# A change to a kernel

A Trainium2 kernel in raw Bass. Each change is traced through the code before it is run; then its result is given, and at the end why.

## The inputs

From the reference program:

~~~python
kernel_name = 'mk_decoder_preln_d2_seqx_r4_7cac3d'
~~~

The reference program's inputs, by name, type and shape:

~~~text
x: float32 [2, 1024, 256]
ctx_1024: float32 [2, 77, 256]
fside_BxSxS2_0: float32 [2, 1024, 77]
L0_attn_in_proj_w: float32 [1024, 256]
L0_attn_conv_w: float32 [512, 1, 4]
L0_attn_conv_b: float32 [512]
L0_attn_x_proj_w: float32 [48, 512]
L0_attn_dt_proj_w: float32 [512, 16]
L0_attn_dt_proj_b: float32 [512]
L0_attn_A_log: float32 [512, 16]
L0_attn_D: float32 [512]
L0_attn_out_proj_w: float32 [256, 512]
L0_xattn_Wq: float32 [256, 256]
L0_xattn_bq: float32 [256]
L0_xattn_Wk: float32 [256, 256]
L0_xattn_bk: float32 [256]
L0_xattn_Wv: float32 [256, 256]
L0_xattn_bv: float32 [256]
L0_xattn_Wo: float32 [256, 256]
L0_xattn_bo: float32 [256]
L0_xattn_distance_scaling: float32 []
L0_ffn_wg: float32 [256, 8]
L0_ffn_w1: float32 [8, 256, 1024]
L0_ffn_w2: float32 [8, 1024, 256]
L1_attn_ln1_g: float32 [256]
L1_attn_ln1_b: float32 [256]
L1_attn_ln2_g: float32 [256]
L1_attn_ln2_b: float32 [256]
L1_attn_ln3_g: float32 [256]
L1_attn_ln3_b: float32 [256]
L1_attn_w_pot: float32 [256, 2]
L1_attn_b_pot: float32 [2]
L1_attn_w_bk: float32 [2, 256]
L1_attn_b_bk: float32 [256]
L1_attn_w_qkv: float32 [256, 1536]
L1_attn_b_qkv: float32 [1536]
L1_attn_w_out: float32 [512, 256]
L1_attn_b_out: float32 [256]
L1_attn_w_ff1: float32 [256, 1024]
L1_attn_b_ff1: float32 [1024]
L1_attn_w_ff2: float32 [1024, 256]
L1_attn_b_ff2: float32 [256]
L1_xattn_Wq: float32 [256, 256]
L1_xattn_bq: float32 [256]
L1_xattn_Wk: float32 [256, 256]
L1_xattn_bk: float32 [256]
L1_xattn_Wv: float32 [256, 256]
L1_xattn_bv: float32 [256]
L1_xattn_Wo: float32 [256, 256]
L1_xattn_bo: float32 [256]
L1_ffn_gate_w: float32 [8, 256]
L1_ffn_w1: float32 [8, 1024, 256]
L1_ffn_w2: float32 [8, 256, 1024]
L1_ffn_w3: float32 [8, 1024, 256]
~~~

## The kernel

This version passes the check below. Parts that the changes do not touch are left out, as marked.

~~~python
from contextlib import ExitStack
import concourse.bass as bass
from concourse import mybir
from concourse.bass import ds
ALU = mybir.AluOpType
ACT = mybir.ActivationFunctionType
F32 = mybir.dt.float32
BF16 = mybir.dt.bfloat16
F32R = mybir.dt.float32r
U32 = mybir.dt.uint32
AX_X = mybir.AxisListType.X
P = 128
B, S, D = 2, 1024, 256
T = B * S
NT = T // P
# ... lines 16 to 20 left out
        self.eng, self.sem, self.n, self.base, self.k = eng, sem, 0, None, 0
# ... lines 22 to 27 left out
    def sync(self):
        if self.base is None:
            self.eng.wait_ge(self.sem, self.n)
        else:
            self.eng.wait_ge(self.sem, self.base + self.k)
# ... lines 33 to 40 left out
class LayerNorm:
    def __init__(self, g, ctx, name, src, dst, dstT, banks, gain=None, bias=None, split=None, stats=None, arrived=None):
# ... lines 43 to 45 left out
        sem = g.semaphores(name + "_")
# ... lines 47 to 53 left out
        self.given = stats is not None
        self.stats = stats if self.given else sb("stats", [P, NT, 6])
# ... lines 56 to 58 left out
    def dve(self, dve):
        ch = Chain(dve, self.chain)
        if not self.given:
            for t in range(NT):
                if self.arrived and t % 4 == 0:
                    dve.wait_ge(self.arrived[t // 4], 16)
                ch.add(dve.bn_stats(self.stats[:, t, :], self.src[:, t, :]))
        for t in range(NT):
            if not self.given:
                dve.wait_ge(self.chain, t + 1)
            ins = dve.bn_aggr(self.mv[:, t, :], self.stats[:, t, :])
# ... lines 70 to 97 left out
    def act_tile(self, act, t):
        act.wait_ge(self.tp_ready, t + 1)
        bank = self.banks[t % len(self.banks)]
# ... lines 101 to 106 left out
        else:
            for k in range(KD):
                ins = act.activation(self.dstT[:, k, t * P:(t + 1) * P], bank[:, k * P:(k + 1) * P], ACT.Identity,
                                     bias=self.bias[:, k:k + 1], scale=self.gain[:, k:k + 1])
# ... lines 111 to 114 left out
    def pe_tile(self, pe, t):
# ... lines 116 to 118 left out
        bank = self.banks[t % len(self.banks)]
        for k in range(KD):
            ins = pe.transpose(bank[:, k * P:(k + 1) * P], self.dst[:, t, k * P:(k + 1) * P], self.g.ident[:, :])
        ins.then_inc(self.tp_ready, 1)
def keep_busy(pe, bank, g, n):
    for _ in range(n):
        pe.transpose(bank[:, 0:P], g.ident[:, :], g.ident[:, :])
# ... lines 126 to 129 left out
class G:
# ... lines 131 to 138 left out
    def keep_stats(self, dve, stats, rows, updated, t):
        if t:
            dve.wait_ge(updated, t)
            dve.bn_stats(stats[:, t - 1, :], rows[:, t - 1, :])
# ... lines 143 to 146 left out
def same_place(nc, name, shape, dtype):
    with nc.sbuf_tensor(name, shape, dtype) as t:
        return t
def setup(g, ctx, a):
    nc = g.nc
    sb = lambda n, s, dt=F32: ctx.enter_context(nc.sbuf_tensor(n, s, dt))
    g.X = sb("X", [P, NT, D])
    g.XTr = same_place(nc, "XTr", [P, KD, T], F32R)
    g.XT = sb("XT", [P, KD, T])
    g.ident = sb("ident", [P, P])
    g.upper = sb("upper", [P, P])
    g.ones = sb("ones", [P, P])
    g.stats = sb("x_stats", [P, NT, 6])
    g.eps = sb("eps", [P, 2])
    g.ps = ctx.enter_context(nc.psum_tensor("ps", [P, 8, 512], F32))
    g.PS = [g.ps[:, i, :] for i in range(8)]
    const_chain = g.semaphores("s_")("const_chain")
    g.x_loaded = [nc.alloc_semaphore(name=f"x_loaded{j}") for j in range(NT // 4)]
    with nc.Block() as block:
        @block.sync
        def _(sp):
            for j in range(NT // 4):
                sp.dma_start(g.X[:, 4 * j:4 * j + 4, :], a["x"][:, 4 * j:4 * j + 4, :]).then_inc(g.x_loaded[j], 16)
        @block.gpsimd
        def _(pool):
            ch = Chain(pool, const_chain)
            ch.add(pool.memset(g.ident[:, :], 0.0))
# ... lines 174 to 177 left out
            ch.add(pool.affine_select(out=g.ident[:, :], in_=g.ident[:, :], compare_op=ALU.not_equal, fill=1.0,
# ... lines 179 to 181 left out
DI, NS, DC, R = 512, 16, 4, 16
# ... lines 183 to 186 left out
TC = W // P
# ... lines 188 to 192 left out
def at(steps, p):
    return [i for i, q in enumerate(steps) if q == p]
def mamba(g, a):
    nc = g.nc
    PS = g.PS
    with ExitStack() as ctx:
        sb = lambda n, s, dt=F32: ctx.enter_context(nc.sbuf_tensor(n, s, dt))
        sem = g.semaphores("m_")
# ... lines 201 to 209 left out
        XN = sb("m_XN", [P, TC, D])
# ... lines 211 to 218 left out
        BT = sb("BT", [P, 2, TC, NS])
# ... lines 220 to 252 left out
        with nc.Block() as block:
# ... lines 254 to 275 left out
            def _(pe):
# ... lines 277 to 282 left out
                def rows_to_columns(k, j):
                    out = bank(j, xt_ready, k * 2 + j + 1)
                    pe.wait_ge(xn_ready, k * TC + 2 * j + 2)
                    for t in range(2):
                        for kd in range(KD):
                            m = (t * KD + kd) * P
                            ins = pe.transpose(out[:, m:m + P], XN[:, 2 * j + t, kd * P:(kd + 1) * P], g.ident[:, :])
# ... lines 290 to 315 left out
                def transpose_b(k):
                    out = bank(1, bt_ready, k + 1)
                    pe.wait_ge(xp_ready, k + 1)
                    for t in range(TC):
                        ins = pe.transpose(out[:, t * NS:(t + 1) * NS], XP[0:NS, t * P:(t + 1) * P], g.ident[0:NS, 0:NS])
# ... lines 321 to 324 left out
                def transpose_dtx(k, c):
                    out = bank(dtx_bank(k, c), dtxt_ready, k * CI + c + 1)
                    pe.wait_ge(dtx_ready, k * CI + c + 1)
                    for t in range(TC):
                        ins = pe.transpose(out[:, t * P:(t + 1) * P], DTX[:, c, t * P:(t + 1) * P], g.ident[:, :])
# ... lines 330 to 337 left out
                def transpose_gated(k, t):
                    out = bank(t % 2, g_ready, k * TC + t + 1)
                    pe.wait_ge(y_used, k * TC + t + 1)
                    for c in range(CI):
                        ins = pe.transpose(out[:, c * P:(c + 1) * P], ZT[:, t, c * P:(c + 1) * P], g.ident[:, :])
# ... lines 343 to 355 left out
                def bring_u(G):
# ... lines 357 to 361 left out
                    for t in range(TC):
                        ins = pe.transpose(PS[4 + G % UR][:, t * P:(t + 1) * P], UT[:, n % 2, t, c * P:(c + 1) * P], g.ident[:, :])
                    ins.then_inc(u_ready, 1)
                def sum_up(G):
# ... lines 366 to 368 left out
                    for t in range(TC):
                        ins = pe.matmul(PS[t][:, c * P:(c + 1) * P], HC[:, G % YR, t * P:(t + 1) * P], g.ident[:, :],
# ... lines 371 to 429 left out
            def _(act):
# ... lines 431 to 438 left out
                def first_tap(c):
                    act.wait_ge(in_full, c + 1)
                    act.activation(DT[:, 0, c, :], PS[6 + c % 2][:, :], ACT.Identity, bias=conv_b[:, c:c + 1],
                                   scale=conv_w[:, c, DC - 1:DC]).then_inc(tap_ready, 1)
# ... lines 443 to 463 left out
                def magnitude(k, c):
# ... lines 465 to 467 left out
                    act.activation(EA[:, c, :], EA[:, c, :], ACT.Exp, scale=-1.0).then_inc(exp_ready, 1)
# ... lines 469 to 479 left out
                def times_b(N, t):
# ... lines 481 to 486 left out
                    act.activation(UT[:, N % 2, t, :], DTXT[:, k % 2, t, :], ACT.Copy,
                                   scale=BT[:, k % 2, t, n:n + 1]).then_inc(ut_ready, 1)
                def decay(G):
# ... lines 490 to 494 left out
                    act.activation(dA[:, G % AR, :], DT[:, k % 2, c, :], ACT.Exp, scale=nA[:, c, n:n + 1]).then_inc(da_ready, 1)
# ... lines 496 to 555 left out
            def _(dve):
                ch, fix = Chain(dve, conv_step), Chain(dve, corr_step)
                def statistics(lo, hi):
                    for t in range(lo, hi):
                        if t % 4 == 0:
                            dve.wait_ge(x_loaded[t // 4], 16)
                        dve.bn_stats(g.stats[:, t, :], g.X[:, t, :]).then_inc(stats_done, 1)
                    for t in range(lo, hi):
                        dve.wait_ge(stats_done, t + 1)
                        ins = dve.bn_aggr(mv[:, t, :], g.stats[:, t, :])
# ... lines 566 to 568 left out
                def normalize(k, t):
                    i = k * TC + t
                    dve.tensor_scalar(XN[:, t, :], g.X[:, i, :], mv[:, i, 0:1], rstd[:, i:i + 1],
# ... lines 572 to 622 left out
                def add_rows(k, j):
                    dve.wait_ge(o_full, k * 2 + j + 1)
                    rows = g.X[:, k * TC + 2 * j:k * TC + 2 * j + 2, :]
# ... lines 626 to 685 left out
            def _(pool):
# ... lines 687 to 721 left out
                for c in range(CI):
                    ins = pool.tensor_tensor(skip_diag[:, c, :], g.ident[:, :], skip[:, c:c + 1].to_broadcast([P, P]), ALU.mult)
# ... lines 724 to 726 left out
                def normalize(k, t):
# ... lines 728 to 731 left out
                    pool.tensor_scalar(XN[:, t, :], g.X[:, i, :], mv[:, i, 0:1], rstd[:, i:i + 1],
# ... lines 733 to 757 left out
def attention(g, a, pre, sparse):
    nc = g.nc
    ps, PS = g.ps, g.PS
    with ExitStack() as ctx:
        sb = lambda n, s, dt=F32: ctx.enter_context(nc.sbuf_tensor(pre + n, s, dt))
        sem = g.semaphores(pre)
# ... lines 764 to 778 left out
        if sparse:
            SC = sb("SC", [P, NT, NH, SK])
# ... lines 781 to 791 left out
            XN = SC[:, 0:4, :, :].rearrange("p a h s -> p (a h s)")[:, 0:NT * D].rearrange("p (t d) -> p t d", d=D)
        else:
            LB = sb("LB", [P, NT, SK])
            scaling = sb("scaling", [P, 2])
            SC = sb("SC", [P, 2, NH, SK])
            mx, sm, rs = sb("mx", [P, 2, NH]), sb("sm", [P, 2, NH]), sb("rs", [P, 2, NH])
            xn_room = sb("xn", [P, NT, D])
            XN = xn_room[:, :, :]
# ... lines 800 to 803 left out
        ln = LayerNorm(g, ctx, pre + "ln", g.X, XN, g.XT, PS[0:4], stats=g.x_stats)
# ... lines 805 to 824 left out
        with nc.Block() as block:
# ... lines 826 to 861 left out
            def _(pool):
# ... lines 863 to 878 left out
                for j in range(4):
                    rows = g.X[:, 4 * j:4 * j + 4, :]
# ... lines 881 to 885 left out
                def scale(n):
# ... lines 887 to 889 left out
                if sparse:
                    for k, (first, last) in enumerate(groups):
# ... lines 892 to 898 left out
                else:
                    for n in range(NT + 1):
                        if n < NT:
                            subtract(n)
                        if n >= 1:
                            scale(n - 1)
            @block.tensor
            def _(pe):
# ... lines 907 to 940 left out
                def transpose_weights(i):
# ... lines 942 to 944 left out
                    for h in range(2):
                        if before >= 0:
                            pe.wait_ge(pta_ready, 3 * before + h + 1)
                        for m in range(NCH - 1):
                            ins = pe.transpose(PS[room(i) + h][:, m * P:(m + 1) * P], weights[:, h * HW + m * P:h * HW + (m + 1) * P],
                                               g.ident[:, :])
# ... lines 951 to 953 left out
                    for h in range(2):
                        ins = pe.transpose(PS[room(i) + 2][0:LASTW, h * P:(h + 1) * P], weights[:, (h + 1) * HW - LASTW:(h + 1) * HW],
                                           g.ident[:, :])
# ... lines 957 to 975 left out
                def project(i):
                    out = PS[room(i) + 3][:, D:2 * D]
                    if i == 0:
                        pe.wait_ge(o_loaded, 32)
                        pe.wait_ge(bo_added, 4)
                    pe.wait_ge(otc_ready, i + 1)
                    if i < kept:
                        pe.matmul(out, g.ident[:, :], g.X[:, i, :], start=True, stop=False)
                    for h in range(2):
                        ins = pe.matmul(out, OT[:, i % 2, h * P:(h + 1) * P], wo[:, h, :],
                                        start=(h == 0 and i >= kept), stop=(h == 1))
                    ins.then_inc(o_ready, 1)
                for j in range(T // 512):
                    queries(j)
                    if j == 0:
                        pe.wait_ge(kbd_ready, 2 * B)
                        pe.wait_ge(vs_ready, B)
                        pe.wait_ge(ln.xt_ready, NT)
                        pe.wait_ge(q_used, KD)
                    if sparse:
                        if j >= 1:
                            pe.wait_ge(sc_copied, j)
                        scores(j)
                    elif j < 3:
                        if j >= 1:
                            pe.wait_ge(sc_used, j)
                        scores(j)
                pe.wait_ge(q_used, KD * (T // 512))
                if sparse:
                    for i in range(T // 512, NT):
                        if score_bank(i) == score_bank(i - 1):
                            pe.wait_ge(sc_copied, i)
                        else:
                            pe.wait_ge(sc_copied, i - 1)
                        scores(i)
                    pe.wait_ge(sc_copied, NT)
# ... lines 1012 to 1018 stand in the diff
                            if first <= n - 1 < last:
                                weigh_values(n - 1)
                            if first <= n - 2 < last:
                                project(n - 2)
                else:
                    for n in range(2, NT + 3):
                        if n >= 3:
                            weigh_values(n - 3)
                        if n + 1 < NT:
                            pe.wait_ge(sc_used, n + 1)
                            scores(n + 1)
                        if n >= 3:
                            project(n - 3)
                        if n - 2 < NT:
                            transpose_weights(n - 2)
            @block.scalar
            def _(act):
                ln.act_std(act)
                ch = Chain(act, act_chain)
                act.wait_ge(k_loaded, 48)
                for k in range(KD):
                    act.wait_ge(k_ready, k + 1)
                    act.activation(KT[:, k, :], PS[4 + k][:, 0:B * SK], ACT.Identity, bias=bk[:, k:k + 1]).then_inc(kt_ready, 1)
                act.wait_ge(q_loaded, 32)
                act.activation(bq[:, :], bq[:, :], ACT.Copy, scale=HD ** -0.5).then_inc(bq_scaled, 1)
                if not sparse:
                    act.wait_ge(b_loaded, 32)
                    ch.add(act.activation(LB[:, :, :], LB[:, :, :], ACT.Ln, bias=g.eps[:, 1:2]))
                    ch.add(act.activation(scaling[:, 1:2], scaling[:, 0:1], ACT.Abs))
                    ch.sync()
                    ch(act.mul(scaling[:, 1:2], scaling[:, 1:2], -1.0))
                    act.activation(LB[:, :, :], LB[:, :, :], ACT.Copy, scale=scaling[:, 1:2]).then_inc(lb_ready, 1)
# ... lines 1051 to 1056 left out
                for j in range(T // 512):
                    for f in range(KD):
                        act.wait_ge(q_ready, KD * j + f + 1)
                        act.activation(QT[:, f, j * 512:(j + 1) * 512], PS[4 + (KD * j + f) % 2][:, :], ACT.Identity,
                                       bias=bq[:, f:f + 1], scale=HD ** -0.5).then_inc(q_used, 1)
# ... lines 1062 to 1083 left out
                def keep_rows(i):
                    act.wait_ge(o_ready, i + 1)
                    act.activation(g.X[:, i, :], PS[room(i) + 3][:, D:2 * D], ACT.Copy).then_inc(x_kept, 1)
# ... lines 1087 to 1105 left out
            def _(dve):
# ... lines 1107 to 1120 left out
                if sparse:
# ... lines 1122 to 1185 left out
                    for i in range(FIRST):
                        dve.wait_ge(x_kept, i + 1)
                        dve.bn_stats(g.stats[:, i, :], g.X[:, i, :])
                    for i in range(FIRST, NT):
                        dve.wait_ge(o_ready, i + 1)
                        dve.tensor_tensor(g.X[:, i, :], g.X[:, i, :], PS[room(i) + 3][:, D:2 * D], ALU.add).then_inc(x_ready, 1)
                        dve.wait_ge(x_ready, i - FIRST + 1)
                        dve.bn_stats(g.stats[:, i, :], g.X[:, i, :])
                else:
# ... lines 1195 to 1214 left out
                    for i in range(NT):
                        dve.wait_ge(x_kept, i + 1)
                        dve.bn_stats(g.stats[:, i, :], g.X[:, i, :])
    g.x_stats = g.stats
# ... lines 1219 to 1229 left out
class Router:
# ... lines 1231 to 1234 left out
        sem = g.semaphores(pre + "r_")
# ... lines 1236 to 1273 left out
    def dve_places(self, dve, ch):
        dve.sem_inc(self.oh_ready, 1)
# ... lines 1276 to 1284 left out
def ffn0(g, a):
    nc, PS = g.nc, g.PS
    with ExitStack() as ctx:
        sb = lambda n, s, dt=F32: ctx.enter_context(nc.sbuf_tensor("f0_" + n, s, dt))
        sem = g.semaphores("f0_")
        WR = 2
        w1, w2 = sb("w1", [P, WR, KD, F]), sb("w2", [P, WR, FC, D])
        XN = sb("XN", [P, NT, D])
        rt = Router(g, ctx, "f0_")
        gate, low, loc, slot, keep, gk, t1 = (sb(n, [P, NT]) for n in ("gate", "low", "loc", "slot", "keep", "gk", "t1"))
        NB, HALF = E * CB, FC // 2
        SL, BK, LW = (sb(n, [P, NT]) for n in ("SL", "BK", "LW"))
        SLI = sb("SLI", [P, NT], mybir.dt.int32)
        blk, lane, tile_no, row_no = sb("blk", [P, NB]), sb("lane", [P, P]), sb("tile_no", [P, NT]), sb("row_no", [P, 1])
        slot_id, unused = sb("slot_id", [P, NB]), sb("unused", [P, NB])
        slot_row, slot_out = sb("slot_row", [P, NB], U32), sb("slot_out", [P, NB], U32)
        AH, EQ, BH = sb("AH", [P, NT, P], BF16), sb("EQ", [P, NT, NB], BF16), sb("BH", [P, NT, 2 * NB], BF16)
        zeros = sb("zeros", [P, 2 * D])
        kept = g.XT[:, :, :].rearrange("p k n -> p (k n)").rearrange("p (b d) -> p b d", d=D)
        DIT = sb("DIT", [P, 2, 2, KD, CAP], F32R)
        h1, h2 = sb("h1", [P, 2, KD, F], F32R), sb("h2", [P, 2, FC, D], F32R)
        l1, l2 = sb("l1", [P, 2, KD, F], F32R), sb("l2", [P, 2, FC, D], F32R)
        HT = sb("HT", [P, 2, 2, FC, CAP], F32R)
        xn_rows = nc.dram_tensor("f0_xn_rows", (T + 1, D), F32).ap()
        y_rows = nc.dram_tensor("f0_y_rows", (T + 1 + NB * P, D), F32).ap()
        ln = LayerNorm(g, ctx, "f0_ln", g.X, XN, g.XT, PS[0:4], stats=g.x_stats)
        chain, wg_loaded = sem("chain"), sem("wg_loaded")
        w1_loaded, w2_loaded = ([sem(f"{n}{i}") for i in range(WR)] for n in ("w1_loaded", "w2_loaded"))
        zeroed, cleared, xn_stored = sem("zeroed"), sem("cleared"), sem("xn_stored")
        consts, ah_ready, bh_ready = sem("consts"), sem("ah_ready"), sem("bh_ready")
        ids_summed, ids_ready, outs_ready, scattered = sem("ids_summed"), sem("ids_ready"), sem("outs_ready"), sem("scattered")
        rows_in = [sem(f"rows_in{i}") for i in range(NB)]
        dtp_ready, dit_ready = sem("dtp_ready"), sem("dit_ready")
        h_ready, ht_ready, eo_ready, eo_copied = sem("h_ready"), sem("ht_ready"), sem("eo_ready"), sem("eo_copied")
        gathered = [sem(f"gathered{i}") for i in range(NT // 2)]
        wh1_ready, wh2_ready, wl1_ready = sem("wh1_ready"), sem("wh2_ready"), sem("wl1_ready")
# ... lines 1321 to 1326 stand in the diff
                sp.dma_start(rt.wg[:, :, :], a["f0_wg"]).then_inc(wg_loaded, 16)
                def load_up(e):
                    if e >= WR:
                        sp.wait_ge(wl1_ready, e - WR + 1)
                    sp.dma_start(w1[:, e % WR, :, :], a["f0_w1"][e]).then_inc(w1_loaded[e % WR], 16)
                def load_down(e):
                    if e >= WR:
                        sp.wait_ge(wl2_first, e - WR + 1)
                        sp.wait_ge(wl2_second, e - WR + 1)
                    sp.dma_start(w2[:, e % WR, :, :], a["f0_w2"][e]).then_inc(w2_loaded[e % WR], 16)
                for e in range(WR):
                    load_up(e)
                    load_down(e)
                sp.wait_ge(zeroed, 1)
                sp.dma_start(xn_rows[0:1, :].rearrange("a (p c) -> (a p) c", c=2), zeros[:, 0:2]).then_inc(xn_stored, 16)
                for j in range(NT // 4):
                    sp.wait_ge(ln.xn_ready, 4 * (j + 1))
                    sp.dma_start(xn_rows[1 + 4 * j * P:1 + 4 * (j + 1) * P, :].rearrange("(t p) d -> p t d", p=P),
                                 XN[:, 4 * j:4 * j + 4, :]).then_inc(xn_stored, 16)
                for q in range(NT // 2):
                    sp.dma_start(y_rows[1 + q * 2 * P:1 + (q + 1) * 2 * P, :].rearrange("(p r) d -> p (r d)", r=2),
                                 zeros[:, :]).then_inc(cleared, 16)
                sp.wait_ge(rows_in[CB - 1], 16)
                for e in range(WR, E):
                    load_up(e)
                    load_down(e)
                sp.wait_ge(scattered, 16 * NB)
                for j in range(NT // 2):
                    sp.dma_start(XN[:, 2 * j:2 * j + 2, :],
                                 y_rows[1 + 2 * j * P:1 + 2 * (j + 1) * P, :].rearrange("(t p) d -> p t d", p=P)).then_inc(gathered[j], 16)
                for j in range(NT // 2):
                    sp.wait_ge(gathered[j], 16)
            @block.gpsimd
# ... lines 1360 to 1409 left out
            def _(pe):
                for n in range(64):
                    pe.transpose(PS[7][:, 0:P], g.ident[:, :], g.ident[:, :])
# ... lines 1413 to 1427 left out
                def take_rows(e):
                    for s in range(CB):
                        pe.wait_ge(rows_in[CB * e + s], 16)
                        if e >= 1:
                            pe.wait_ge(ditl_ready, CB * (e - 1) + s + 1)
                        for k in range(KD):
                            ins = pe.transpose(PS[s][:, k * P:(k + 1) * P], kept[:, CB * e + s, k * P:(k + 1) * P], g.ident[:, :])
                        ins.then_inc(dtp_ready, 1)
                def up(e):
                    pe.wait_ge(wl1_ready, e + 1)
                    pe.wait_ge(ditl_ready, CB * (e + 1))
                    for f in range(FC):
                        n = FC * e + f
                        if n >= 4:
                            pe.wait_ge(ht_ready, n - 3)
                        for kd in range(KD):
                            ins = products(pe, up_banks[n % 4][:, 0:CAP], h1[:, e % 2, kd, f * P:(f + 1) * P],
                                           l1[:, e % 2, kd, f * P:(f + 1) * P],
                                           DIT[:, 0, e % 2, kd, :], DIT[:, 1, e % 2, kd, :], kd == 0, kd == KD - 1)
                        ins.then_inc(h_ready, 1)
                def down(e):
                    if e >= 1:
                        pe.wait_ge(eo_copied, CB * e)
                    for f in range(FC):
                        pe.wait_ge(ht_ready, FC * e + f + 1)
                        if f == 0:
                            pe.wait_ge(wl2_first, e + 1)
                        if f == HALF:
                            pe.wait_ge(wl2_second, e + 1)
                        for s in range(CB):
                            ins = products(pe, PS[5 + s][:, 0:D], HT[:, 0, e % 2, f, s * P:(s + 1) * P], HT[:, 1, e % 2, f, s * P:(s + 1) * P],
                                           h2[:, e % 2, f, :], l2[:, e % 2, f, :], f == 0, f == FC - 1)
                            if f == FC - 1:
                                ins.then_inc(eo_ready, 1)
                take_rows(0)
                for e in range(E):
                    up(e)
# ... lines 1465 to 1470 stand in the diff
                    act.wait_ge(w1_loaded[e % WR], 16 * (e // WR + 1))
                    if e == 1:
                        act.wait_ge(wh1_ready, 1)
                    if e >= 2:
                        act.wait_ge(h_ready, FC * (e - 1))
                    act.activation(h1[:, e % 2, :, :], w1[:, e % WR, :, :], ACT.Copy).then_inc(wh1_ready, 1)
                def high_down(e):
                    act.wait_ge(w2_loaded[e % WR], 16 * (e // WR + 1))
                    if e >= 2:
                        act.wait_ge(eo_ready, CB * (e - 1))
                    act.activation(h2[:, e % 2, :, :], w2[:, e % WR, :, :], ACT.Copy).then_inc(wh2_ready, 1)
                def rows_high(e):
                    for s in range(CB):
                        act.wait_ge(dtp_ready, CB * e + s + 1)
                        act.activation(DIT[:, 0, e % 2, :, s * P:(s + 1) * P], PS[s][:, 0:D].rearrange("p (k n) -> p k n", k=KD),
                                       ACT.Copy).then_inc(dit_ready, 1)
                def results(e):
                    for s in range(CB):
                        act.wait_ge(eo_ready, CB * e + s + 1)
                        act.activation(kept[:, CB * e + s, :], PS[5 + s][:, 0:D], ACT.Copy).then_inc(eo_copied, 1)
                ln.act(act)
                high_up(1)
                act.wait_ge(wh2_ready, 1)
                high_down(1)
                act.wait_ge(rt.exp_in, 1)
                act.activation(rt.EX[:, :, :], rt.L[:, :, :], ACT.Exp).then_inc(rt.exp_out, 1)
                rows_high(0)
                up_banks = (PS[2], PS[3], PS[4], PS[7])
                for e in range(E):
                    if e >= 1:
                        results(e - 1)
                    for f in range(FC):
                        n = FC * e + f
                        act.wait_ge(h_ready, n + 1)
                        act.activation(HT[:, 0, e % 2, f, :], up_banks[n % 4][:, 0:CAP], ACT.Relu).then_inc(hth_ready, 1)
                    if e + 1 < E:
                        rows_high(e + 1)
                    if 1 <= e and e + 1 < E:
                        high_down(e + 1)
# ... lines 1510 to 1515 stand in the diff
                ln.dve(dve)
                dve.wait_ge(w1_loaded[0], 16)
                dve.tensor_copy(h1[:, 0, :, :], w1[:, 0, :, :]).then_inc(wh1_ready, 1)
                dve.wait_ge(w2_loaded[0], 16)
                dve.tensor_copy(h2[:, 0, :, :], w2[:, 0, :, :]).then_inc(wh2_ready, 1)
                dve.wait_ge(wh1_ready, 1)
                dve.tensor_tensor(l1[:, 0, :, :], w1[:, 0, :, :], h1[:, 0, :, :].bitcast(F32), ALU.subtract).then_inc(wl1_ready, 1)
                dve.wait_ge(wh2_ready, 1)
                dve.tensor_tensor(l2[:, 0, HALF:FC, :], w2[:, 0, HALF:FC, :], h2[:, 0, HALF:FC, :].bitcast(F32),
                                  ALU.subtract).then_inc(wl2_second, 1)
                dve.wait_ge(rt.const, 3)
                dve.wait_ge(rt.logits_ready, 1)
                lg = PS[4][:, 0:NTE].rearrange("p (t e) -> p t e", e=E)
                ch(dve.tensor_reduce(t1[:, :], lg, AX_X, ALU.max))
                dve.tensor_tensor(rt.L[:, :, :], lg, rt.wide(t1[:, :]), ALU.subtract).then_inc(rt.exp_in, 1)
                dve.wait_ge(rt.exp_in, 1)
                ch(dve.tensor_scalar(rt.A2[:, :, :], rt.L[:, :, :], 0.0, None, ALU.is_equal))
                rt.dve_first(dve, ch, rt.A2[:, :, :], rt.OH[:, :, :], low[:, :])
                rt.dve_places(dve, ch)
                ch(dve.tensor_tensor(rt.A1[:, :, :], rt.PL[:, :, :], rt.OH[:, :, :], ALU.mult))
                ch(dve.tensor_reduce(loc[:, :], rt.A1[:, :, :], AX_X, ALU.add))
                ch(dve.tensor_scalar(keep[:, :], loc[:, :], float(CAP), None, ALU.is_lt))
                ch(dve.scalar_tensor_tensor(slot[:, :], low[:, :], float(CAP), loc[:, :], ALU.mult, ALU.add))
                ch(dve.tensor_scalar(t1[:, :], keep[:, :], -BIG, BIG + float(E * CAP), ALU.mult, ALU.add))
                ch(dve.tensor_tensor(SL[:, :], slot[:, :], t1[:, :], ALU.add))
                ch(dve.tensor_copy(SLI[:, :], SL[:, :]))
                ch(dve.tensor_scalar(SLI[:, :], SLI[:, :], 7, None, ALU.arith_shift_right))
                ch(dve.tensor_copy(BK[:, :], SLI[:, :]))
                ch(dve.scalar_tensor_tensor(LW[:, :], BK[:, :], -float(P), SL[:, :], ALU.mult, ALU.add))
                dve.wait_ge(consts, 5)
                ch(dve.tensor_tensor(EQ[:, :, :], blk[:, :].unsqueeze(1).to_broadcast([P, NT, NB]),
                                     BK[:, :].unsqueeze(2).to_broadcast([P, NT, NB]), ALU.is_equal))
                dve.tensor_tensor(BH[:, :, 0:NB], EQ[:, :, :], tile_no[:, :].unsqueeze(2).to_broadcast([P, NT, NB]),
                                  ALU.mult).then_inc(bh_ready, 1)
                dve.tensor_scalar(BH[:, :, NB:2 * NB], EQ[:, :, :], row_no[:, 0:1], None, ALU.mult).then_inc(bh_ready, 1)
                for hf in range(2):
                    ts = slice(8 * hf, 8 * hf + 8)
                    dve.tensor_tensor(AH[:, ts, :], lane[:, :].unsqueeze(1).to_broadcast([P, 8, P]),
                                      LW[:, ts].unsqueeze(2).to_broadcast([P, 8, P]), ALU.is_equal).then_inc(ah_ready, 1)
                def low_down_first(e):
                    dve.wait_ge(wh2_ready, e + 1)
                    dve.tensor_tensor(l2[:, e % 2, 0:HALF, :], w2[:, e % WR, 0:HALF, :], h2[:, e % 2, 0:HALF, :].bitcast(F32),
                                      ALU.subtract).then_inc(wl2_first, 1)
                dve.wait_ge(ids_summed, 1)
                ch(dve.tensor_copy(slot_id[:, :], PS[7][:, NB:2 * NB]))
                ch(dve.scalar_tensor_tensor(slot_id[:, :], PS[7][:, 0:NB], float(P), slot_id[:, :], ALU.mult, ALU.add))
                dve.tensor_copy(slot_row[:, :], slot_id[:, :]).then_inc(ids_ready, 1)
                low_down_first(0)
                low_down_first(1)
                ch(dve.scalar_tensor_tensor(unused[:, :], slot_id[:, :], 0.0, unused[:, :], ALU.is_equal, ALU.mult))
                dve.tensor_tensor(slot_out[:, :], slot_id[:, :], unused[:, :], ALU.add).then_inc(outs_ready, 1)
                dve.wait_ge(rt.exp_out, 1)
# ... lines 1568 to 1573 stand in the diff
                        dve.wait_ge(dit_ready, CB * e + s + 1)
                        rows = slice(s * P, (s + 1) * P)
                        dve.tensor_tensor(DIT[:, 1, e % 2, :, rows], PS[s][:, 0:D].rearrange("p (k n) -> p k n", k=KD),
                                          DIT[:, 0, e % 2, :, rows].bitcast(F32), ALU.subtract).then_inc(ditl_ready, 1)
                rows_low(0)
                for e in range(E):
                    for f in range(FC):
                        n = FC * e + f
                        dve.wait_ge(hth_ready, n + 1)
                        dve.scalar_tensor_tensor(HT[:, 1, e % 2, f, :], up_banks[n % 4][:, 0:CAP], 0.0,
                                                 HT[:, 0, e % 2, f, :].bitcast(F32), ALU.max, ALU.subtract).then_inc(ht_ready, 1)
                    if e + 1 < E:
# ... lines 1586 to 1597 stand in the diff
def ffn1(g, a):
    nc, PS = g.nc, g.PS
    I32 = mybir.dt.int32
    with ExitStack() as ctx:
        sb = lambda n, s, dt=F32: ctx.enter_context(nc.sbuf_tensor("f1_" + n, s, dt))
        sem = g.semaphores("f1_")
        WSZ = 2 * KD * F + FC * D
        PART = WSZ // 3
        W = sb("W", [P, 4 * WSZ], F32R)
        stage = sb("stage", [P, 3, PART])
        XN = sb("XN", [P, NT, D])
        rt = Router(g, ctx, "f1_")
        OH1, OH2, AB, MK, LG = (sb(n, [P, NT, E]) for n in ("OH1", "OH2", "AB", "MK", "LG"))
        m1, m2, low, mult1, mult2, t1 = (sb(n, [P, NT]) for n in ("m1", "m2", "low", "mult1", "mult2", "t1"))
        SL, BK, LW = (sb(n, [P, 2, NT]) for n in ("SL", "BK", "LW"))
        SLI = sb("SLI", [P, 2, NT], I32)
        lane, tile_no, pair_no = sb("lane", [P, P]), sb("tile_no", [P, NT]), sb("pair_no", [P, 2])
        slot_id, unused = sb("slot_id", [P, MB]), sb("unused", [P, MB])
        slot_row = sb("slot_row", [P, MB], I32)
        slot_out = sb("slot_out", [P, MB], U32)
        nb, start, ends = (sb(n, [P, E]) for n in ("nb", "start", "ends"))
        nbi = sb("nbi", [P, E], I32)
        blk = sb("blk", [P, MB])
        cmp = sb("cmp", [P, MB, E])
        tab = sb("tab", [P, 3, MB + 1])
        tabi = sb("tabi", [P, 3, MB + 1], I32)
        zeros = sb("zeros", [P, 2])
        DI = sb("DI", [P, 4, D])
        kept = g.XT[:, :, :].rearrange("p k n -> p (k n)").rearrange("p (b d) -> p b d", d=D)
        DIT = sb("DIT", [P, 2, 2, KD, P], F32R)
        onehots = same_place(nc, "f1_onehots", [P, 2, NT, P + 3 * MB], BF16)
        AH, EQ, BH = onehots[:, :, :, 0:P], onehots[:, :, :, P:P + MB], onehots[:, :, :, P + MB:P + 3 * MB]
        HT = sb("HT", [P, 2, 2, FC, P], F32R)
        SG, HH = (XN[:, 8 * q:8 * q + 8, :].rearrange("p t d -> p (t d)").rearrange("p (u f) -> p u f", f=F) for q in range(2))
# ... lines 1632 to 1637 left out
        ln = LayerNorm(g, ctx, "f1_ln", g.X, XN, g.XT, PS[0:4], stats=g.x_stats)
# ... lines 1639 to 1652 left out
        gathered = [sem(f"gathered{i}") for i in range(NT // 2)]
        hi_ready, lo_ready, ditl_ready, htl_ready = sem("hi_ready"), sem("lo_ready"), sem("ditl_ready"), sem("htl_ready")
        added, up_free, room_free, out_stored = sem("added"), sem("up_free"), sem("room_free"), sem("out_stored")
# ... lines 1656 to 1662 left out
        with nc.Block() as block:
            @block.sync
            def _(sp):
# ... lines 1666 to 1670 left out
                for j in range(NT // 4):
                    sp.wait_ge(ln.xn_ready, 4 * (j + 1))
                    sp.dma_start(xn_rows[1 + 4 * j * P:1 + 4 * (j + 1) * P, :].rearrange("(t p) d -> p t d", p=P),
                                 XN[:, 4 * j:4 * j + 4, :]).then_inc(xn_stored, 16)
# ... lines 1675 to 1697 left out
                for j in range(NT // 2):
                    sp.dma_start(GR[:, 2 * j:2 * j + 2, :, :],
                                 y_rows[1 + 4 * j * P:1 + 4 * (j + 1) * P, :].rearrange("(t p q) d -> p t q d", p=P, q=2)).then_inc(
                        gathered[j], 16)
                for j in range(NT // 2):
                    sp.wait_ge(added, 4 * (j + 1))
                    sp.dma_start(g.out[:, 2 * j:2 * j + 2, :], g.X[:, 2 * j:2 * j + 2, :]).then_inc(out_stored, 16)
                sp.wait_ge(out_stored, 16 * (NT // 2))
            @block.gpsimd
            def _(pool):
# ... lines 1708 to 1722 left out
                def split(e, before):
                    for q in range(3):
                        p = 3 * e + q
                        hi, lo = high_part(p), low_part(p)
                        if q == 0:
                            pool.wait_ge(h3_ready, before + 1)
                            pool.sem_inc(up_free, 1)
                            pool.wait_ge(up_free, e - 1)
                        if q == 2:
                            pool.wait_ge(eo_ready, before + 1)
                            pool.sem_inc(room_free, 1)
# ... lines 1734 to 1783 left out
            def _(pe):
                for n in range(32):
                    pe.transpose(PS[7][:, 0:P], g.ident[:, :], g.ident[:, :])
# ... lines 1787 to 1803 left out
                def take_rows(k):
# ... lines 1805 to 1812 left out
                    for kd in range(KD):
                        ins = pe.transpose(PS[6][:, kd * P:(kd + 1) * P], rows[:, kd * P:(kd + 1) * P], g.ident[:, :])
# ... lines 1815 to 1830 left out
                def turn(k):
# ... lines 1832 to 1834 left out
                    for hf in range(2):
                        for c in range(4):
                            f = 4 * hf + c
                            ins = pe.transpose(PS[7 if hf else 4][:, c * P:(c + 1) * P], HH[:, k % 2, f * P:(f + 1) * P], g.ident[:, :])
# ... lines 1839 to 1850 left out
                pe.sem_inc(eo_ready, 1)
                pe.sem_inc(h3_ready, 1)
# ... lines 1853 to 1864 left out
            def _(act):
# ... lines 1866 to 1874 left out
                for q in range(2):
                    act.wait_ge(eq_ready, q + 1)
                    act.activation(BH[:, q, :, MB:2 * MB], EQ[:, q, :, :], ACT.Copy, scale=pair_no[:, q:q + 1]).then_inc(bp_ready, 1)
# ... lines 1878 to 1904 left out
            def _(dve):
# ... lines 1906 to 1932 left out
                for q, oh in enumerate((OH1, OH2)):
# ... lines 1934 to 1959 left out
                dve.sem_inc(ids_ready, 1)
# ... lines 1961 to 1969 left out
                dve.sem_inc(slots_ready, 1)
# ... lines 1971 to 1978 left out
                def weight(m, banned, out, q):
                    ch(dve.tensor_tensor(v3(rt.A2), v3(AB), rt.wide(m), ALU.max))
                    if q:
                        ch(dve.tensor_tensor(v3(rt.L), v3(LG), rt.wide(m), ALU.subtract))
                        ch(dve.tensor_scalar(v3(rt.L), v3(rt.L), 0.0, None, ALU.min))
                        dve.sem_inc(rt.exp_in, 1)
# ... lines 1985 to 2015 left out
                for j in range(NT // 2):
                    dve.wait_ge(gathered[j], 16)
                    for q, m in enumerate((mult1, mult2)):
                        for t in range(2 * j, 2 * j + 2):
                            if q:
                                dve.wait_ge(added, 4 * j + t % 2 + 1)
                            dve.scalar_tensor_tensor(g.X[:, t, :], GR[:, t, q, :], m[:, t:t + 1], g.X[:, t, :], ALU.mult,
                                                     ALU.add).then_inc(added, 1)
# ... lines 2024 to 2026 left out
ETA, DT_STEP, FLOOR = 0.1, 0.01, 0.1
GS = 8
NG = CL // GS
def mixer1(g, a):
    nc = g.nc
    with ExitStack() as ctx:
        Hrow = ctx.enter_context(nc.sbuf_tensor("Hrow", [P, NT, D], F32))
        x = Scratch(nc)
        XN = ctx.enter_context(nc.sbuf_tensor("h_XN", [P, NT, D], F32))
# ... lines 2036 to 2038 left out
        mixer_core(g, a, Hrow, XN, x, w, halves)
        g.end_stage()
        gelu_ffn(g, a, Hrow, w, halves)
        g.x_stats = g.stats
# ... lines 2043 to 2106 left out
def mixer_core(g, a, Hrow, XN, x, w, halves):
    nc, PS, ps = g.nc, g.PS, g.ps
    NP = PAIRS
    NQ = 2 * PAIRS * P
    with ExitStack() as ctx:
        sb = lambda n, s, dt=F32: ctx.enter_context(nc.sbuf_tensor("h_" + n, s, dt))
        sem = g.semaphores("h_")
# ... lines 2114 to 2139 left out
        h_stats = g.stats
        VV, KS = (XN[:, 4 * i:4 * i + 4, :].rearrange("p t d -> p (t d)").rearrange("p (s n) -> p s n", s=2) for i in range(2))
        PTm = XN[:, 8:16, :].rearrange("p t d -> p (t d)").rearrange("p (s h n) -> p s h n", s=2, n=P)
# ... lines 2143 to 2193 left out
        XQ = g.X[:, :, :].rearrange("p t d -> p (t d)").rearrange("p (f n) -> p f n", n=512)
# ... lines 2195 to 2224 left out
        with nc.Block() as block:
            @block.sync
            def _(s):
# ... lines 2228 to 2239 left out
                for q in range(4):
                    s.dma_start(x_rows[:, q * 1024:(q + 1) * 1024], g.X[:, 4 * q:4 * q + 4, :].rearrange("p t d -> p (t d)")).then_inc(x_kept, 16)
# ... lines 2242 to 2253 left out
                for q in range(4):
                    s.dma_start(g.X[:, 4 * q:4 * q + 4, :].rearrange("p t d -> p (t d)"), x_rows[:, q * 1024:(q + 1) * 1024]).then_inc(x_back, 16)
                s.wait_ge(x_back, 64)
            @block.gpsimd
            def _(pool):
# ... lines 2259 to 2276 left out
                for i in range(3):
                    pool.tensor_copy(S3[:, 32 * i + 4:32 * i + 7], g.ident[0:3, 0:3]).then_inc(ak_ready, 1)
# ... lines 2279 to 2347 left out
            def _(pe):
# ... lines 2349 to 2352 left out
                for kd in range(KD):
                    ins = pe.transpose(PS[7][:, 8 + 3 * kd:11 + 3 * kd], w_bk[:, kd * P:(kd + 1) * P], g.ident[0:3, 0:3])
# ... lines 2355 to 2376 left out
                for t in range(NT):
# ... lines 2378 to 2380 left out
                    for k in range(KD):
                        ins = pe.transpose(PS[t % 4][:, k * P:(k + 1) * P], XN[:, t, k * P:(k + 1) * P], g.ident[:, :])
# ... lines 2383 to 2392 left out
                for t in range(NT):
                    ins = pe.transpose(PS[0][:, 5 * t:5 * t + 5], POT[:, t * P:(t + 1) * P], g.ident[0:5, 0:5])
# ... lines 2395 to 2397 left out
                for c, bank in enumerate((4, 5, 6, 7)):
# ... lines 2399 to 2445 left out
                def turn_terms(j):
                    for c in range(4):
                        ins = pe.transpose(PS[TERMS[j]][0:CK, c * P:(c + 1) * P], CT71[:, 4 * j + c, :], g.ident[:, :])
# ... lines 2449 to 2543 left out
                def keys(t):
# ... lines 2545 to 2551 left out
                    for q in range(NP):
                        ins = pe.transpose(PS[3][:, q * P:(q + 1) * P], QK[:, r, NP + q, tt * P:(tt + 1) * P], g.ident[:, :])
# ... lines 2554 to 2577 left out
                def turn(t):
# ... lines 2579 to 2582 left out
                    for k in range(KD):
                        ins = pe.transpose(PS[t % 2][:, k * P:(k + 1) * P], XR[:, t % 2, k * P:(k + 1) * P], g.ident[:, :])
# ... lines 2585 to 2600 left out
            def _(act):
# ... lines 2602 to 2615 left out
                for t in range(NT):
# ... lines 2617 to 2619 left out
                    if t == 0:
                        act.wait_ge(mu_summed, 1)
                        act.activation(nmu[:, :], PS[7][:, 16:19], ACT.Copy, scale=-1.0 / D).then_inc(mu_ready, 1)
                    if t % GT == 1 and t > GT:
                        copy_potential(t // GT - 1)
                    if t == 2 * GT + 1:
                        act.wait_ge(gram_summed, 1)
                        act.activation(gram[:, 0:3], PS[7][:, 24:27], ACT.Copy, scale=1.0 / D).then_inc(gram_ready, 1)
                        act.activation(gram[:, 3:6], PS[7][:, 27:30], ACT.Copy, scale=2.0 / D).then_inc(gram_ready, 1)
# ... lines 2629 to 2632 left out
                act.activation(tbl[:, :], std1[:, 0:1], ACT.Exp, scale=-1.0)
                act.wait_ge(w_loaded, W_ALL)
                act.activation(h_out[:, :, :], w.w_out, ACT.Copy, scale=ETA).then_inc(wh_ready, 1)
                act.wait_ge(sp_in, 1)
                ch(act.activation(sp[:, 1, :], sp[:, 0, :], ACT.Abs))
                ch(act.activation(sp[:, 2, :], sp[:, 1, :], ACT.Exp, scale=-1.0))
# ... lines 2639 to 2647 left out
                act.activation(nLc[:, :], PS[3][:, 0:NT], ACT.Copy, scale=-1.0).then_inc(lc_copied, 1)
# ... lines 2649 to 2658 left out
                for j in range(4):
                    act.wait_ge(lb_ready, j + 1)
                    act.activation(EB[:, 4 * j:4 * j + 4, :], PS[4 + j][:, :].rearrange("p (t n) -> p t n", n=P), ACT.Exp,
                                   scale=-DT_STEP).then_inc(eb_ready, 1)
# ... lines 2663 to 2667 left out
                act.activation(DM[:, :, :], DM[:, :, :], ACT.Exp, scale=-DT_STEP)
                act.wait_ge(ks_in, 1)
                act.activation(ks[:, :], x.lt[:, :], ACT.Exp, scale=-DT_STEP)
                act.activation(dec[:, :], Lt[:, :], ACT.Exp, scale=-DT_STEP).then_inc(dm_out, 1)
# ... lines 2672 to 2685 left out
                for k in range(KD):
                    act.activation(w.w1[:, k, :], w.w1[:, k, :], ACT.Copy, scale=w.g3[:, k:k + 1]).then_inc(up_scaled, 1)
# ... lines 2688 to 2708 left out
                for t in range(NT + 3):
# ... lines 2710 to 2714 left out
                    if t < NT:
# ... lines 2716 to 2718 left out
                        act.activation(KS[:, t % 2, :], PS[3][:, :], ACT.Copy, scale=ks[:, t:t + 1]).then_inc(ks_ready, 1)
# ... lines 2720 to 2742 left out
            def _(dve):
# ... lines 2744 to 2754 left out
                for t in range(NT):
                    dve.tensor_scalar(XN[:, t, :], g.X[:, t, :], mv0[:, t, 0:1], rstd1[:, t:t + 1],
# ... lines 2757 to 2760 left out
                for t in range(NT):
                    ch.add(dve.tensor_scalar(Hrow[:, t, :], g.X[:, t, :], mv0[:, t, 0:1], rstd0[:, t:t + 1], ALU.subtract, ALU.mult))
                ch.sync()
                dve.sem_inc(x_read, 1)
                dve.wait_ge(tp_ready, NT)
                dve.tensor_reduce(mk2[:, :], g.ident[0:64, 0:64].rearrange("p (t m) -> p m t", m=4), AX_X, ALU.add).then_inc(masks_ready, 1)
                dve.tensor_reduce(fold2[:, :], g.ident[0:64, 0:64].rearrange("p (t m) -> p t m", m=4), AX_X, ALU.add).then_inc(masks_ready, 1)
# ... lines 2768 to 2791 left out
                dve.sem_inc(sp_in, 1)
# ... lines 2793 to 2852 left out
                dve.sem_inc(mm_ready, 1)
# ... lines 2854 to 2875 left out
                dve.sem_inc(ia_ready, 1)
# ... lines 2877 to 2915 left out
                dve.sem_inc(aa_ready, 1)
# ... lines 2917 to 2957 left out
                dve.sem_inc(c_ready, 1)
# ... lines 2959 to 3005 left out
                def add_out(t):
# ... lines 3007 to 3012 left out
                    dve.bn_stats(h_stats[:, t, :], Hrow[:, t, :]).then_inc(stats_ready, 1)
# ... lines 3014 to 3049 left out
def gelu_ffn(g, a, Hrow, w, halves):
    nc, PS = g.nc, g.PS
    with ExitStack() as ctx:
        sb = lambda n, s, dt=F32: ctx.enter_context(nc.sbuf_tensor("g_" + n, s, dt))
        sem = g.semaphores("g_")
# ... lines 3055 to 3063 left out
        with nc.Block() as block:
            @block.gpsimd
            def _(pool):
                for t in range(NT):
                    pool.tensor_tensor(g.X[:, t, :], g.X[:, t, :], bf2[:, :], ALU.add).then_inc(sums, 1)
                for t in range(NT):
                    pool.wait_ge(sums, NT + t)
                    pool.tensor_tensor(g.X[:, t, :], g.X[:, t, :], Hrow[:, t, :], ALU.add).then_inc(sums, 1)
# ... lines 3072 to 3111 left out
            def _(dve):
# ... lines 3113 to 3118 left out
                for j in range(NG):
# ... lines 3120 to 3122 left out
                    for t in range(GT * j, GT * (j + 1)):
                        dve.wait_ge(y_ready, t + 1)
                        dve.tensor_tensor(g.X[:, t, :], g.X[:, t, :], PS[4 + t % 4][:, 0:D], ALU.add).then_inc(y_used, 1)
                        g.keep_stats(dve, g.stats, g.X, y_used, t)
                g.keep_stats(dve, g.stats, g.X, y_used, NT)
STAGES = [mamba, xattn0, ffn0, mixer1, xattn1, ffn1]
def build(nc, a, out, which=range(6)):
    g = G(nc)
    g.out = out
    with ExitStack() as ctx:
# ... lines 3133 to 3139 left out
        with nc.semaphore("stored") as stored, nc.Block() as block:
            @block.sync
            def _(sp):
                sp.dma_start(out, g.X[:, :, :]).then_inc(stored, 16)
# ... lines 3144 to 3210 left out
~~~

## The check

Each version is built for the chip and then run in the instruction-level simulator with its race detector on. The run must end, and the outputs must be finite and agree with the reference within bounds. A version can fail by a data race, a semaphore race, a deadlock, NaN or inf, wrong values, a read of memory that it has not written, or a refusal by the build. The simulator fills memory that was never written with NaN and refuses most reads of bytes that still belong to an earlier tile. The race detector takes semaphore waits and drains, with what follows from them, as order. Queue order serves between TensorE's matmuls and transposes, except in the row-tile case below; on another engine it does not order a compute instruction's write after an earlier compute instruction's read, whatever the distance. It also counts as data races, when nothing orders them, two engines on one PSUM bank and 32-partition quadrant, reads included; two matmuls from different row tiles of one tiling mode into one bank and quadrant; and two Pool instructions in which different Q7 cores both read or both write the same 16 partitions, the cores being counted from each operand's start partition. A wait on an engine's compute instruction covers its earlier compute instructions. Most reads of SBUF or PSUM bytes last written under another tensor's name are refused, padding included.

## Change 1, to the kernel above

~~~diff
--- before.py
+++ after.py
@@ -1012,7 +1012,6 @@
                     for k, (first, last) in enumerate(groups):
                         pe.wait_ge(top_ready, k + 1)
                         pe.transpose(PS[0][0:2, 0:P], top[:, :], g.ident[:, :]).then_inc(topt_ready, 1)
-                        keep_busy(pe, PS[1], g, 28)
                         for n in range(first, last + 2):
                             if n < last:
                                 transpose_weights(n)
@@ -1321,6 +1320,7 @@
         wl2_first, wl2_second = sem("wl2_first"), sem("wl2_second")
         ditl_ready, hth_ready = sem("ditl_ready"), sem("hth_ready")
         added = sem("added")
+        gk_ready, y_scaled, y_summed, sum_read = sem("gk_ready"), sem("y_scaled"), sem("y_summed"), sem("sum_read")
         with nc.Block() as block:
             @block.sync
             def _(sp):
@@ -1465,6 +1465,15 @@
                     if e + 1 < E:
                         take_rows(e + 1)
                     down(e)
+                for i in range(NT // 4):
+                    t = 4 * i + 2
+                    pe.matmul(PS[i][:, :], g.ident[:, :], g.X[:, t:t + 2, :].rearrange("p t d -> p (t d)"), start=True, stop=False)
+                for i in range(NT // 4):
+                    t = 4 * i + 2
+                    pe.wait_ge(y_scaled, 2 * i + 2)
+                    pe.matmul(PS[i][:, :], g.ident[:, :], XN[:, t:t + 2, :].rearrange("p t d -> p (t d)"),
+                              start=False, stop=True).then_inc(y_summed, 1)
+                keep_busy(pe, PS[7], g, 30)
             @block.scalar
             def _(act):
                 def high_up(e):
@@ -1510,6 +1519,16 @@
                     if e + 2 < E:
                         high_up(e + 2)
                 results(E - 1)
+                act.wait_ge(gk_ready, 1)
+                for i in range(NT // 4):
+                    act.wait_ge(gathered[2 * i + 1], 16)
+                    for t in (4 * i + 2, 4 * i + 3):
+                        act.activation(XN[:, t, :], XN[:, t, :], ACT.Copy, scale=gk[:, t:t + 1]).then_inc(y_scaled, 1)
+                for i in range(NT // 4):
+                    t = 4 * i + 2
+                    act.wait_ge(y_summed, i + 1)
+                    act.wait_ge(sum_read, 2 * i + 2)
+                    act.activation(g.X[:, t:t + 2, :].rearrange("p t d -> p (t d)"), PS[i][:, :], ACT.Copy)
             @block.vector
             def _(dve):
                 ch = Chain(dve, chain)
@@ -1568,6 +1587,8 @@
                 ch(dve.tensor_reduce(t1[:, :], rt.EX[:, :, :], AX_X, ALU.add))
                 ch(dve.reciprocal(gate[:, :], t1[:, :]))
                 ch(dve.tensor_tensor(gk[:, :], gate[:, :], keep[:, :], ALU.mult))
+                ch.sync()
+                dve.sem_inc(gk_ready, 1)
                 up_banks = (PS[2], PS[3], PS[4], PS[7])
                 def rows_low(e):
                     for s in range(CB):
@@ -1586,12 +1607,19 @@
                         rows_low(e + 1)
                     if 1 <= e and e + 1 < E:
                         low_down_first(e + 1)
-                for t in range(NT):
-                    if t % 2 == 0:
-                        dve.wait_ge(gathered[t // 2], 16)
-                    dve.scalar_tensor_tensor(g.X[:, t, :], XN[:, t, :], gk[:, t:t + 1], g.X[:, t, :], ALU.mult, ALU.add).then_inc(added, 1)
-                    g.keep_stats(dve, g.stats, g.X, added, t)
-                g.keep_stats(dve, g.stats, g.X, added, NT)
+                for n, j in enumerate((0, 2, 1, 4, 3, 6, 5, 7)):
+                    if j % 2 == 0:
+                        dve.wait_ge(gathered[j], 16)
+                        for t in (2 * j, 2 * j + 1):
+                            dve.scalar_tensor_tensor(g.X[:, t, :], XN[:, t, :], gk[:, t:t + 1], g.X[:, t, :], ALU.mult,
+                                                     ALU.add).then_inc(added, 1)
+                        for t in (2 * j, 2 * j + 1):
+                            dve.wait_ge(added, t // 4 * 2 + t % 2 + 1)
+                            dve.bn_stats(g.stats[:, t, :], g.X[:, t, :])
+                    else:
+                        dve.wait_ge(y_summed, j // 2 + 1)
+                        for t in (2 * j, 2 * j + 1):
+                            dve.bn_stats(g.stats[:, t, :], PS[j // 2][:, t % 2 * D:t % 2 * D + D]).then_inc(sum_read, 1)
     g.x_stats = g.stats
 MB = 2 * T // P + E - 1
 KEPT = 16
~~~

### Trace

1. The hunks, in order.
 - Attention, sparse branch: `keep_busy(pe, PS[1], g, 28)` goes. It touches PS[1] only and no semaphore.
 - ffn0 names: `gk_ready, y_scaled, y_summed, sum_read` are added.
 - ffn0 PE tail: two matmuls into each of PS[0..3], from g.X and from XN tiles 4i+2 and 4i+3, then `keep_busy(pe, PS[7], g, 30)`.
 - ffn0 ACT tail: scales those XN tiles in place, then copies PS[0..3] into g.X.
 - ffn0 DVE middle: `ch.sync()` and `dve.sem_inc(gk_ready, 1)` after gk.
 - ffn0 DVE tail: even j adds in g.X as before, odd j takes bn_stats from PSUM, with a new count on `added`.

2. Removed block. Does any wait go with the 28 transposes? `keep_busy` calls `pe.transpose(bank[:, 0:P], ...)` and the printed body has no increment. The neighbours are the `topt_ready` transpose into PS[0] and `transpose_weights(n)`, which carries its own `pta_ready` wait where `before >= 0`. A block that only writes a scratch bank and signals nothing takes no order away.

3. Are PS[0..3] free when the first new matmuls start? They follow `down(E-1)`, and have no wait of their own.
 - PS[0] and PS[1] (PS[s], s < CB; down holds PS[5+s] and up holds PS[7], so CB is at most 2) are read by `rows_high` on ACT and `rows_low` on DVE. `up(E-1)` has `pe.wait_ge(ditl_ready, CB * (e + 1))`, which is CB*E, the last rows_low. Each rows_low waits `dit_ready` first, so the ACT reads are included.
 - PS[2] and PS[3] are up banks, read by the Relu on ACT and by `scalar_tensor_tensor` on DVE. `down(E-1)` waits `ht_ready` up to FC*(E-1)+FC = FC*E, the last DVE read, itself behind `hth_ready`.
 All readers of the four banks are finished before the first `start=True`.

4. PS[7] under `keep_busy`. It is an up bank also (n % 4 == 3). The same ht_ready count FC*E closes its two readers; slot_id was read from it earlier on DVE, and a wait on a later DVE instruction covers that. ACT `results(E-1)` may still read PS[5] or PS[6], which are other banks.

5. The accumulation groups. i = 0: PS[0][:, :] is 512 fp32, 2 KiB, one bank. The X matmul has start=True, the XN matmul start=False, stop=True. Between them PE opens groups in PS[1..3], each another bank. The Trainium skill's page on PSUM says the clearing matmul reaches only the bank of its output, so the open groups do not disturb each other. The moving operand is 2 tiles * 256 = 512 columns, within the limit that page and the TensorE page give; `g.ident` is the fp32 stationary operand, as fp32 X and XN are moving. The lhsT is the identity, so the sum is X + XN, given finite data.

6. Can the identity product spread a NaN across partitions? XN at that point comes from y_rows: `cleared` DMAs write zeros to rows 1 to T and the scatter writes results. The former DVE add already consumed all 16 of those tiles, so they hold finite values. gk is finite for the same use.

7. XN scaling on ACT. i = 0: `act.wait_ge(gathered[2 * i + 1], 16)` is gathered[1], whose DMA fills `XN[:, 2:4, :]`; t = 2, 3. i = 2: gathered[5], tiles 10, 11. i = 3: gathered[7], tiles 14, 15. Each semaphore takes one DMA of 16. PE waits y_scaled >= 2, 4, 6, 8 and ACT makes 2 per i, so the matmul reads both scaled tiles. DVE reads tiles 0, 1, 4, 5, 8, 9, 12, 13 only, so nobody else touches the in-place tiles.

8. gk for ACT. gk is written through `ch(...)`; the body of `__call__` is left out, but the added `ch.sync()` waits `self.sem` to the chain's count, provided the call counts its instruction, which every other dependent pair in this code needs as well. Only then does `sem_inc(gk_ready, 1)` run, so the sequencer increment cannot precede the write. ACT waits gk_ready >= 1. The scale is a [P,1] fp32 pointer with ACT.Copy, a form the ACT engine accepts.

9. g.X writes by ACT. `act.wait_ge(y_summed, i + 1)` covers the second matmul into PS[i] and all earlier PE instructions, among them the first-loop read of X tiles 4i+2 and 4i+3. Earlier readers in ffn0: the LayerNorm normalization, whose results fed PE transposes and DVE chains long before; PE's own waits on ht_ready carry DVE's past. ACT's own earlier work up to its scaling of tiles 4i+2 and 4i+3 is covered too, because y_summed depends on y_scaled. DVE writes only the even-j tiles.

10. PS[i] between DVE and ACT: reads by both count as a bank conflict. DVE's odd j run 1, 3, 5, 7, with bank j//2 = 0, 1, 2, 3 and 2 increments of sum_read each: totals 2, 4, 6, 8. ACT waits `sum_read` >= 2i+2: 2, 4, 6, 8. So ACT's read of PS[i] follows both bn_stats there, while DVE may go on in PS[i+1], another bank. PE writes PS[i+1] while ACT reads PS[i]; DVE enters PS[i] only after y_summed i+1. No pair shares a bank unordered.

11. The `added` count, a place where the reordered loop could be off. Order 0, 2, 1, 4, 3, 6, 5, 7. Increments: t=0 gives 1, t=1 gives 2, t=4 gives 3, t=5 gives 4, t=8 gives 5, 9 gives 6, 12 gives 7, 13 gives 8. The wait `t // 4 * 2 + t % 2 + 1`: t=0 1, t=1 2, t=4 3, t=5 4, t=8 5, t=13 3*2+1+1 = 8. Each equals the tile's own increment.

12. Stats coverage: even j gives tiles 0, 1, 4, 5, 8, 9, 12, 13; odd j gives 2, 3, 6, 7, 10, 11, 14, 15. All 16 are written. For odd j, `t % 2 * D` is 0 then 256, matching the matmul's (t d) layout. bn_stats reads PSUM with one input, which VectorE may. The old reads of g.stats by LayerNorm lie before many chain waits on DVE.

13. Deadlock. DVE j=1 waits y_summed 1, from PE, which waits y_scaled 2, from ACT, which waits gk_ready (DVE, earlier in its stream) and gathered[1]. The SP gather waits `scattered`, whose pool lines are left out but are unchanged and depend on `results(E-1)`, issued before ACT's new waits. ACT waits for sum_read only after all 8 y_scaled, so DVE is never waiting on something behind that wait. The graph has no cycle.

14. Stage end. ACT's last g.X writes carry no increment; the next reader is mixer1, in a later Block. The old code ended with a bare `bn_stats` whose g.stats the next stage reads, so stage order rests on the Block's end. The exact lines are left out. Four more semaphores: the total cannot be formed from the page.

15. Weighing. No fault was met. The riskiest access is the ACT and DVE double read of PS[0..3], closed by `act.wait_ge(sum_read, 2 * i + 2)`; next is the unguarded first matmul, closed by the ditl_ready and ht_ready waits. Remaining doubt lies in unseen lines. The forecast is a pass.

Verdict before the run: it passes the check (chance of passing: 88 in 100).

### Result

The version passed the check.

## Why change 1 passed

A near version failed with a data race:

~~~text
PsumBankConflict: PSUM bank conflict (core 0): Activation READ(ps) and the earlier DVE READ(ps) both use PSUM bank 0, partitions 0-31, and nothing orders them: the earlier instruction is DVE instruction #793 and engine Activation is only synchronized with DVE instructions through #783.
Prior Instruction I-10754 : DVE BNStats out=[dt.float32@x_stats_set+18:[[96, 128], [1, 6]]] in=[dt.float32@ps_set+256:[[4096, 128], [1, 256]]] 
Current Instruction I-10438 : ACT Activation wait:S[f0_y_summed]>=1 out=[dt.float32@X_set+512:[[4096, 128], [1, 512]]] in=[dt.float32@ps_set:[[4096, 128], [1, 512]], 0, 1, 0] func=ActivationFunctionType.Copy  update:S[f0_x_taken]++1
~~~

From that version to this one:

~~~diff
--- before.py
+++ after.py
@@ -1321,5 +1321,5 @@
         ditl_ready, hth_ready = sem("ditl_ready"), sem("hth_ready")
         added = sem("added")
-        gk_ready, y_scaled, y_summed, x_taken = sem("gk_ready"), sem("y_scaled"), sem("y_summed"), sem("x_taken")
+        gk_ready, y_scaled, y_summed, sum_read = sem("gk_ready"), sem("y_scaled"), sem("y_summed"), sem("sum_read")
         with nc.Block() as block:
             @block.sync
@@ -1528,5 +1528,6 @@
                     t = 4 * i + 2
                     act.wait_ge(y_summed, i + 1)
-                    act.activation(g.X[:, t:t + 2, :].rearrange("p t d -> p (t d)"), PS[i][:, :], ACT.Copy).then_inc(x_taken, 1)
+                    act.wait_ge(sum_read, 2 * i + 2)
+                    act.activation(g.X[:, t:t + 2, :].rearrange("p t d -> p (t d)"), PS[i][:, :], ACT.Copy)
             @block.vector
             def _(dve):
@@ -1619,5 +1620,5 @@
                         dve.wait_ge(y_summed, j // 2 + 1)
                         for t in (2 * j, 2 * j + 1):
-                            dve.bn_stats(g.stats[:, t, :], PS[j // 2][:, t % 2 * D:t % 2 * D + D])
+                            dve.bn_stats(g.stats[:, t, :], PS[j // 2][:, t % 2 * D:t % 2 * D + D]).then_inc(sum_read, 1)
     g.x_stats = g.stats
 MB = 2 * T // P + E - 1
~~~

The weak place is the pair of readers of PS[0..3]. Once `y_summed` reaches i + 1, both DVE (`bn_stats` on `PS[j // 2]`) and ACT (the copy into `g.X`) may read PS[i]. `act.wait_ge(sum_read, 2 * i + 2)` orders them: odd j runs 1, 3, 5, 7, each adding two to `sum_read`, so the totals 2, 4, 6, 8 match ACT's waits for i = 0 to 3.

The near version lacked that wait and the increment on `bn_stats`; ACT waited for `y_summed` alone. Its message names the pair: the copy, I-10438, with `S[f0_y_summed]>=1`, reads 512 columns of bank 0, while `BNStats` I-10754 reads from column 256 into `x_stats_set+18`, that is tile 3 (18 / 6). Neither reader writes the bank.

The rule comes from the check and the message: two engines on one PSUM bank and quadrant need an order, reads included. The Trainium skill's PSUM page agrees: ScalarE and VectorE reads of one bank and quadrant raised `PSUM_COLLISION` in every measured execute. That the near version would collide on a chip is not run.

The other risk, PE overwriting PS[0..3], is closed by the `ditl_ready` waits in `up` and the `ht_ready` waits in `down`, which reach their final counts before the first new matmul.

The trace in hindsight. The forecast was right. Step 10 decided it: it asked whether the ACT and DVE reads of one bank are ordered and closed this with `sum_read` at 2, 4, 6, 8, the very line the near version lacks. Step 3 closed the bank reuse by PE, and step 11's counts for `added` recount correctly, up to 8 for tile 13. Step 13 rested on left-out Pool lines for the scatter, step 8 on the left-out body of the chain's call, and step 14 on the left-out stage end and semaphore total. The pass settles these doubts for the simulator's check only.

To carry over. When a change gives one PSUM bank two reading engines after a shared wait, check that a semaphore also orders the two reads, since on trn2 ScalarE and VectorE reads of one bank and quadrant collide; recount it for each bank.
